# A change to a kernel

A Trainium2 kernel in raw Bass. Each change is traced through the code before it is run; then its result is given, and at the end why.

## The inputs

From the reference program:

~~~python
kernel_name = 'mk_vit_tower_d1_tok_img256_r4_f797e7'
~~~

The reference program's inputs, by name, type and shape:

~~~text
x: float32 [64, 1, 96, 96]
L0_tok_conv_w: float32 [4, 1, 2, 2]
L0_tok_conv_b: float32 [4]
L0_tok_wq: float32 [64, 64]
L0_tok_bq: float32 [64]
L0_tok_wk: float32 [64, 64]
L0_tok_bk: float32 [64]
L0_tok_wv: float32 [64, 64]
L0_tok_bv: float32 [64]
L0_tok_wo: float32 [64, 64]
L0_tok_bo: float32 [64]
L0_attn_nu_log: float32 [64]
L0_attn_theta_log: float32 [64]
L0_attn_gamma_log: float32 [64]
L0_attn_B_re: float32 [64, 64]
L0_attn_B_im: float32 [64, 64]
L0_attn_C_re: float32 [64, 64]
L0_attn_C_im: float32 [64, 64]
L0_ffn_ln1_w: float32 [64]
L0_ffn_ln2_w: float32 [64]
L0_ffn_wq: float32 [64, 64]
L0_ffn_wk: float32 [32, 64]
L0_ffn_wv: float32 [32, 64]
L0_ffn_wo: float32 [64, 64]
L0_ffn_router_w: float32 [8, 64]
L0_ffn_w1: float32 [8, 170, 64]
L0_ffn_w2: float32 [8, 64, 170]
L0_ffn_w3: float32 [8, 170, 64]
~~~

## The kernel

This version passes the check below. Parts that the changes do not touch are left out, as marked.

~~~python
import numpy as np
from contextlib import ExitStack
import concourse.bass as bass
from concourse import mybir
D = 64
S = 144
IMAGES = 64
SIDE = 96
PAIRS = 4
GROUPS = IMAGES // (2 * PAIRS)
ROUNDS = GROUPS // 2
# ... lines 12 to 17 stand in the diff
HP = 32
NE, HID = 8, 170
EH = NE * HID
TILES = -(-EH // 128)
CHUNKS = 3
CW = 2 * W // CHUNKS
QW = CW // 2
# ... lines 25 to 31 stand in the diff
    c = np.zeros((128, C_END), f)
    c[:, C_ID:C_ID + 128] = np.eye(128, dtype=f)
    for p in range(2):
        c[64 * p:64 * p + 64, C_AVG + 64 * p:C_AVG + 64 * p + 64] = 1.0 / D
    c[:, C_CEN:C_CEN + 128] = c[:, C_ID:C_ID + 128] - c[:, C_AVG:C_AVG + 128]
    for h in range(8):
        c[16 * h:16 * h + 16, C_HM + h] = HD ** -0.5
    inv = 1.0 / 10000.0 ** (np.arange(0, HD, 2, dtype=f) / HD)
    fr = np.outer(np.arange(S, dtype=f), inv)
    emb = np.concatenate([fr, fr], -1)
# ... lines 42 to 49 stand in the diff
    s = np.zeros((40, EH), f)
    for e in range(NE):
        s[e, e * HID:(e + 1) * HID] = 1.0
        s[32 + e, e * HID:(e + 1) * HID] = 1.0
    return c, s
def vit_tower(nc, x, conv_w, conv_b, wq, bq, wk, bk, wv, bv, wo, bo, nu_log, theta_log, gamma_log,
# ... lines 56 to 58 left out
    ALU, ACT, AX = mybir.AluOpType, mybir.ActivationFunctionType, mybir.AxisListType
    PI = float(np.pi)
    ctx = ExitStack()
    with ctx:
        def sb(name, shape, dt=fp32):
            return ctx.enter_context(nc.sbuf_tensor(name, shape, dt))
        class Count:
            def __init__(self, name, per):
                self.sem, self.per = ctx.enter_context(nc.semaphore(name)), per
            def at(self, r, n, st=0):
                return r * (2 * self.per) + st * self.per + n
        def one(name):
            return ctx.enter_context(nc.semaphore(name))
        cst = sb("cst", [128, C_END])
        ident = cst[:, C_ID:C_ID + 128]
        avg = cst[:, C_AVG:C_AVG + 128]
        centre = cst[:, C_CEN:C_CEN + 128]
# ... lines 76 to 85 stand in the diff
        k_rot = sb("k_rot", [128, 128])
        w1h, w1l = sb("w1h", [128, EH], f32r), sb("w1l", [128, EH], f32r)
        w3h, w3l = sb("w3h", [128, EH], f32r), sb("w3l", [128, EH], f32r)
        sel = sb("sel", [128, EH], f32r)
        w2t = sb("w2t", [128, TILES, D])
# ... lines 91 to 103 left out
        def both(name, shape, dt=fp32):
            return [sb(f"{name}{st}", shape, dt) for st in range(2)]
# ... lines 106 to 108 left out
        t4 = both("t4", [128, 4, W])
        km = both("km", [128, 8, W])
        kbd = both("kbd", [128, PAIRS, 2, S])
        h1 = both("h1", [128, W])
        h2 = both("h2", [128, W])
        xl = both("xl", [128, W])
# ... lines 115 to 126 stand in the diff
        ot = both("ot", [TC, NTC, 128])
        wrow = both("wrow", [128, 2 * W], f32r)
        xs = both("xs", [128, 2 * W], f32r)
        sg = sb("sg", [128, 2, CW])
        tg = sb("tg", [128, 2, CW])
        hh = sb("hh", [128, 3, CW])
        zin = [t[:, 0:2] for t in km]
        z = [t[:, 2:4] for t in km]
        ab = [t[:, 4:6] for t in km]
        xn = [t[:, 6] for t in km]
        xf = [t[:, 7] for t in km]
        qf = [t[:, 2] for t in km]
        xr = [t[:, :] for t in h1]
# ... lines 140 to 145 stand in the diff
        raw3 = kmf[0][:, RW:2 * RW].rearrange("q (k r c) -> q k r c", k=TILES, r=2)
        raw2 = kmf[0][0:D, 2 * RW:2 * RW + EH]
        raw = kmf[1][:, 0:NR * 128].rearrange("q (a b) -> q a b", a=NR)
        w_full = kmf[1][:, NR * 128:NR * 128 + 1024].rearrange("q (a b) -> q a b", a=2)
        rot_t = kmf[1][:, NR * 128 + 1024:NR * 128 + 1024 + S]
        sel_raw = t4[0][:, :, :].rearrange("q k w -> q (k w)")[0:40, 0:EH]
        PS = ctx.enter_context(nc.psum_tensor("PS", [128, 8, 512], fp32))
        s_zero, s_cst, s_col, s_raw = one("s_zero"), one("s_cst"), one("s_col"), one("s_raw")
# ... lines 154 to 157 left out
        s_dset, s_aset, s_pset = one("s_dset"), one("s_aset"), one("s_pset")
# ... lines 159 to 164 left out
        (s_s1, s_m1, s_d1, s_e1, s_t1, s_pt1, s_o1, s_r1, s_h1) = (
            Count(n, U1) for n in ("s_s1", "s_m1", "s_d1", "s_e1", "s_t1", "s_pt1", "s_o1", "s_r1", "s_h1"))
        s_h1b = Count("s_h1b", 1)
        norms = [{k: Count(f"s_{k}{n}", 1) for k in ("cen", "sq", "var", "ln", "rs", "nx")} for n in range(4)]
        s_b, s_rm, s_ra, s_sc = Count("s_b", 2), Count("s_rm", 4), Count("s_ra", 2), Count("s_sc", 2)
# ... lines 170 to 179 stand in the diff
        s_dup, s_xh, s_xl = Count("s_dup", 1), Count("s_xh", 1), Count("s_xl", 1)
        s_wt, s_wh, s_wl = Count("s_wt", 1), Count("s_wh", 1), Count("s_wl", 1)
        N = 2 * CHUNKS * TILES
        s_g, s_u, s_wb, s_sg, s_tg, s_hh, s_yo = (
            Count(n, N // 2) for n in ("s_g", "s_u", "s_wb", "s_sg", "s_tg", "s_hh", "s_yo"))
# ... lines 185 to 190 left out
            return halves(st, k).rearrange("q a (i s) -> q a i s", s=S)
        def pair_up(ap):
            return ap.rearrange("q (a w) -> q a w", a=2)
        def per_token(t):
# ... lines 195 to 200 stand in the diff
                (V_GA, gamma_log), (V_L1, ln1_w), (V_L2, ln2_w)]
        block = ctx.enter_context(nc.Block())
        @block.sync
        def _(sp):
            sp.dma_start(cst[:, :], consts).then_inc(s_cst, 16)
            sp.dma_start(sel_raw, experts).then_inc(s_cst, 16)
            for k, v in RAWV:
                for p in range(2):
                    sp.dma_start(col[64 * p:64 * p + 64, k:k + 1], v.rearrange("(d a) -> d a", a=1)).then_inc(s_col, 16)
            sp.dma_start(cw[:, :], conv_w.rearrange("c a i j -> (c a i j)").partition_broadcast(TC)).then_inc(s_col, 16)
            sp.dma_start(cb[:, :], conv_b.partition_broadcast(TC)).then_inc(s_col, 16)
            sp.wait_ge(s_zero, 1)
            for p in range(2):
                for k, m in ((R_WQ, wq), (R_WK, wk), (R_WO, wo), (R_WV, wv), (R_BRE, B_re), (R_BIM, B_im),
                             (R_CRE, C_re), (R_CIM, C_im), (R_WQ2, wq2)):
                    sp.dma_start(raw[64 * p:64 * p + 64, k, 64 * p:64 * p + 64], m).then_inc(s_raw, 16)
                for h in range(NH):
                    kv = h // (NH // NKV)
                    r = 64 * p + HD * h
                    sp.dma_start(raw[r:r + HD, R_WK2, 64 * p:64 * p + 64], wk2[HD * kv:HD * kv + HD, :]).then_inc(s_raw, 16)
                for kv in range(NKV):
# ... lines 222 to 229 stand in the diff
                for r in range(2):
                    sp.dma_start(t[:, 0:TILES - 1, r, :], f[0:full, :].rearrange("(k q) c -> q k c", q=128)).then_inc(s_rex, 16)
                    sp.dma_start(t[0:EH - full, TILES - 1, r, :], f[full:EH, :]).then_inc(s_rex, 16)
            sp.dma_start(raw2.rearrange("f (e h) -> f e h", e=NE), w2.rearrange("e f h -> f e h")).then_inc(s_rex, 16)
# ... lines 234 to 261 left out
        def _(pool):
# ... lines 263 to 272 left out
            with pool.Fori(0, ROUNDS) as r:
# ... lines 274 to 279 left out
                for st in range(2):
                    t = t4[st]
                    pool.wait_ge(s_rb.sem, s_rb.at(r, 2, st))
                    nc.gpsimd.tensor_tensor(ab[st][:, 0], t[:, 0], t[:, 1], ALU.subtract).then_inc(s_rc.sem, 1)
                    pool.wait_ge(s_rb.sem, s_rb.at(r, 4, st))
                    nc.gpsimd.tensor_tensor(ab[st][:, 1], t[:, 2], t[:, 3], ALU.add).then_inc(s_rc.sem, 1)
                for n, dst in enumerate((q2, k2)):
                    for st in range(2):
                        t = t4[st]
                        pool.wait_ge(s_rp.sem, r * 8 + 4 * n + 2 * st + 2)
                        nc.gpsimd.tensor_tensor(dst[st][:, :], t[:, 2 * n], t[:, 2 * n + 1], ALU.add).then_inc(s_rq.sem, 1)
                for st in range(2):
                    pool.wait_ge(s_h3.sem, s_h3.at(r, 2 * PAIRS))
                    nc.gpsimd.tensor_tensor(h2[st][:, :], h2[st][:, :], h3[st][:, :], ALU.add).then_inc(s_h23.sem, 1)
        @block.scalar
        def _(act):
            A = nc.scalar.activation
            chain = [0]
            def link(ins):
                chain[0] += 1
                ins.then_inc(s_ach, 1)
                act.wait_ge(s_ach, chain[0])
# ... lines 302 to 308 stand in the diff
            A(lam[:, :], tmp[:, 0:1], ACT.Exp, scale=-1.0).then_inc(s_lin, 1)
            A(tmp[:, 1:2], col[:, V_TH:V_TH + 1], ACT.Exp).then_inc(s_lin, 1)
            A(gam[:, :], col[:, V_GA:V_GA + 1], ACT.Exp).then_inc(s_gam, 1)
            act.wait_ge(s_ang, 1)
            A(ang[:, 6:7], ang[:, 4:5], ACT.Sin).then_inc(s_sin, 1)
            A(ang[:, 7:8], ang[:, 5:6], ACT.Sin).then_inc(s_sin, 1)
            with act.Fori(0, ROUNDS) as r:
                nc.scalar.preload_act_table_set("natural_log_exp_and_others")
                for st in range(2):
                    act.wait_ge(s_img[st], r * 32 + 32)
                    iv = img[st][:, :].rearrange("q (i a j b) -> q i a j b", i=4, a=2, b=2)
                    for c in range(CH):
                        A(y[st][:, c, :].rearrange("q (i j) -> q i j", i=4), iv[:, :, 0, :, 0], ACT.Identity,
                          bias=cb[:, c:c + 1], scale=cw[:, 4 * c:4 * c + 1]).then_inc(s_cv0.sem, 1)
                for st in range(2):
                    for c in range(CH):
                        act.wait_ge(s_ft.sem, s_ft.at(r, 1 + c // 2, st))
                        src = PS[:, 4 * st + c // 2, (c % 2) * 144:(c % 2) * 144 + 144].rearrange("q (k i b) -> q k i b", k=3, i=PAIRS)
                        dst = xf[st].rearrange("q (i c b k) -> q c k i b", i=PAIRS, c=CH, k=3)[:, c]
                        A(dst, src, ACT.Copy).then_inc(s_xe.sem, 1)
                for st in range(2):
                    act.wait_ge(s_q.sem, s_q.at(r, 1, st))
# ... lines 331 to 347 stand in the diff
                for st in range(2):
                    act.wait_ge(s_h1.sem, s_h1.at(r, 2 * U1 - 1 + st))
                    A(h1[st][:, :], h1[st][:, :], ACT.Identity, bias=bvo[:, 0:1]).then_inc(s_h1b.sem, 1)
                def norm(n, e):
                    s = norms[n]
                    before = {0: s["cen"], 1: s["cen"], 2: norms[1]["nx"], 3: s_h3}[n]
                    for st in range(2):
                        if n == 3:
                            act.wait_ge(s_h3.sem, s_h3.at(r, 2 * PAIRS - 1 + st))
                        else:
                            act.wait_ge(before.sem, before.at(r, 1, st))
                        if n < 2:
                            A(pair_up(sq[st]), halves(st, 0), ACT.Square).then_inc(s["sq"].sem, 1)
                        else:
                            A(sq[st], (xl if n == 2 else h3)[st][:, :], ACT.Square).then_inc(s["sq"].sem, 1)
                    for st in range(2):
                        act.wait_ge(s["var"].sem, s["var"].at(r, 1, st))
                        A(pair_up(rstd[st]), halves(st, 2), ACT.Ln, bias=eps[:, e:e + 1]).then_inc(s["ln"].sem, 1)
                        act.wait_ge(s["ln"].sem, s["ln"].at(r, 1, st))
                        A(rstd[st], rstd[st], ACT.Exp, scale=-0.5).then_inc(s["rs"].sem, 1)
                norm(0, 0)
                norm(1, 0)
                norm(2, 1)
                for st in range(2):
                    act.wait_ge(s_rq.sem, r * 4 + 2 + st + 1)
# ... lines 373 to 404 stand in the diff
                    A(re[st][:, :, :], rl[st][:, :, :], ACT.Exp).then_inc(s_re.sem, 1)
                    act.wait_ge(s_dup.sem, s_dup.at(r, 1, st))
                    A(xs[st][:, :].rearrange("q (c w) -> q c w", c=CHUNKS), PS[:, 4 * st + 1:4 * st + 4, 0:CW],
                      ACT.Copy).then_inc(s_xh.sem, 1)
                for st in range(2):
                    act.wait_ge(s_wt.sem, s_wt.at(r, 1, st))
                    A(wrow[st][0:40, :].rearrange("q (c w) -> q c w", c=CHUNKS), PS[0:40, 4 * st + 1:4 * st + 4, 0:CW],
                      ACT.Copy).then_inc(s_wh.sem, 1)
                for n in range(N):
# ... lines 414 to 417 left out
                    A(sg[0:m, n % 2], PS[0:m, n % 2, 0:CW], ACT.Silu).then_inc(s_sg.sem, 1)
                for st in range(2):
                    act.wait_ge(s_ot.sem, s_ot.at(r, 1, st))
                    act.wait_ge(s_out[st], r * 32 + 1)
                    A(ot[st][:, :, :].rearrange("q (a c) e -> q a (c e)", a=2), PS[0:TC, 2 * st:2 * st + 2, 0:CW],
                      ACT.Copy).then_inc(s_oe.sem, 1)
        @block.vector
        def _(dve):
            V = nc.vector
            chain = [0]
            def link(ins):
                chain[0] += 1
# ... lines 430 to 436 stand in the diff
            dve.wait_ge(s_lin, 2)
            link(V.tensor_copy(ang[:, 0:1], tmp[:, 1:2]))
            link(V.tensor_scalar_add(ang[:, 1:2], ang[:, 0:1], PI / 2))
            link(V.tensor_scalar(ang[:, 2:4], ang[:, 0:2], 1 / (2 * PI), 12582912.0, ALU.mult, ALU.add))
# ... lines 441 to 473 left out
            for k, dst in ((R_WQ2, q_rot), (R_WK2, k_rot)):
                a = wt[:, k, :].rearrange("q (h r j) -> q h r j", r=2, j=HD // 2)
                b = dst[:, :].rearrange("q (h r j) -> q h r j", r=2, j=HD // 2)
                V.tensor_scalar(b[:, :, 0], a[:, :, 1], -1.0, None, ALU.mult).then_inc(s_dset, 1)
                V.tensor_copy(b[:, :, 1], a[:, :, 0]).then_inc(s_dset, 1)
            for j, (wh, wl) in enumerate(((w1h, w1l), (w3h, w3l))):
                for k in range(3):
# ... lines 481 to 486 left out
                    V.tensor_tensor(wl[:, lo:hi_], w, wh[:, lo:hi_].bitcast(fp32), ALU.subtract).then_inc(s_ev, 1)
            for k, (b, t0, t1) in enumerate(((1, 0, 8), (2, 8, TILES))):
                dve.wait_ge(s_tr, 10 + k)
                full = t1 if t1 < TILES else TILES - 1
                V.tensor_copy(w2t[:, t0:full, :].rearrange("q a b -> q (a b)"), PS[:, b, 0:D * (full - t0)]).then_inc(s_dset, 1)
                if full < t1:
                    m = rows(full)
# ... lines 494 to 499 stand in the diff
                    iv = img[st][:, :].rearrange("q (i a j b) -> q i a j b", i=4, a=2, b=2)
                    for t in range(1, 4):
                        for c in range(CH):
                            if t == 1:
# ... lines 504 to 507 left out
                            V.scalar_tensor_tensor(out=yc, in0=iv[:, :, t // 2, :, t % 2], scalar=cw[:, 4 * c + t:4 * c + t + 1],
                                                   in1=yc, op0=ALU.mult, op1=ALU.add).then_inc(s_cv.sem, 1)
                for st in range(2):
                    dve.wait_ge(s_k.sem, s_k.at(r, 1, st))
                    for p in range(2):
                        q = slice(64 * p, 64 * p + 64)
                        V.tensor_scalar(kbd[st][q, :, p, :].rearrange("q (a i) s -> q a i s", a=2), psum_quads(st, 0)[q],
                                        col[q, V_BK:V_BK + 1], None, ALU.add).then_inc(s_ke.sem, 1)
                def attn1_close(w):
# ... lines 517 to 519 left out
                    V.reciprocal(rc[st][:, 0:HS], b[:, HS:2 * HS]).then_inc(s_r1.sem, 1)
# ... lines 521 to 536 left out
                def scale(n, dst):
                    s = norms[n]
                    for st in range(2):
                        dve.wait_ge(s["rs"].sem, s["rs"].at(r, 1, st))
                        src = halves(st, 0) if n < 2 else pair_up((xl if n == 2 else h3)[st][:, :])
                        V.tensor_tensor(pair_up(dst[st]), src, pair_up(rstd[st]), ALU.mult).then_inc(s["nx"].sem, 1)
                scale(0, xn)
                for st in range(2):
                    dve.wait_ge(s_b.sem, s_b.at(r, 2, st))
                    re_in, im_in = psum_quads(st, 0), psum_quads(st, 2)
                    for k, (v, c) in enumerate(((re_in, rot_cos), (im_in, rot_sin), (im_in, rot_cos), (re_in, rot_sin))):
                        V.tensor_tensor(quads(t4[st][:, k]), v, per_token(c[:, :]), ALU.mult).then_inc(s_rm.sem, 1)
                for st in range(2):
                    for k in range(2):
                        dve.wait_ge(s_ra.sem, s_ra.at(r, k + 1, st))
                        V.tensor_tensor_scan(z[st][:, k], decay[:, :], zin[st][:, k], 0.0, ALU.mult, ALU.add).then_inc(s_sc.sem, 1)
                    for k, (j, c) in enumerate(((0, rot_cos), (1, rot_sin), (0, rot_sin), (1, rot_cos))):
                        dve.wait_ge(s_sc.sem, s_sc.at(r, 2, st))
                        V.tensor_tensor(quads(t4[st][:, k]), quads(z[st][:, j]), per_token(c[:, :]), ALU.mult).then_inc(s_rb.sem, 1)
                for st in range(2):
                    dve.wait_ge(s_y.sem, s_y.at(r, 1, st))
                    V.tensor_tensor(pair_up(h2[st][:, :]), pair_up(h1[st][:, :]), halves(st, 0), ALU.add).then_inc(s_h2.sem, 1)
                scale(1, [t[:, :] for t in xl])
                scale(2, xr)
                for n, s in enumerate((s_q2, s_k2)):
                    for st in range(2):
# ... lines 563 to 604 stand in the diff
                def route(st):
                    def wide(k):
                        return rm[st][:, k, :].unsqueeze(2).broadcast_to(full)
                    step = [0]
# ... lines 609 to 648 left out
                def finish(c):
# ... lines 650 to 654 left out
                    V.tensor_tensor(h2[st][:, t], h2[st][:, t], PS[:, 6 + c % 2, 0:QW], ALU.add).then_inc(s_h4.sem, 1)
                for n in range(N):
# ... lines 657 to 661 left out
                    V.tensor_tensor(tg[0:m, n % 2], sg[0:m, n % 2], PS[0:m, 2 + n % 2, 0:CW], ALU.mult).then_inc(s_tg.sem, 1)
# ... lines 663 to 666 left out
                    V.tensor_tensor(hh[0:m, n % 3], tg[0:m, n % 2], PS[0:m, 4 + n % 2, 0:CW], ALU.mult).then_inc(s_hh.sem, 1)
                    if n % TILES == 3 and n > TILES:
                        finish(n // TILES - 1)
                finish(2 * CHUNKS - 1)
        @block.tensor
# ... lines 672 to 678 stand in the diff
                if k % 4 == 3:
                    last.then_inc(s_tr, 1)
            pe.wait_ge(s_rex, 9 * 16)
            for j, src in enumerate((raw1, raw3)):
                for k in range(TILES):
# ... lines 684 to 687 left out
                    last = nc.tensor.transpose(PS[:, (3 + n) % 8, (k % 4) * 128:(k % 4) * 128 + m],
                                               src[0:m, k].rearrange("q r c -> q (r c)"), ident[0:m, 0:m])
                    if k % 4 == 3 or k == TILES - 1:
                        last.then_inc(s_tr, 1)
            pe.wait_ge(s_ev, 3)
            for k in range(TILES):
                m = rows(k)
                last = nc.tensor.transpose(PS[0:m, 1 + k // 8, (k % 8) * D:(k % 8 + 1) * D], raw2[:, 128 * k:128 * k + m],
                                           ident[0:D, 0:D])
# ... lines 697 to 705 stand in the diff
            def product(st, k, w, src, sem):
                for a in range(2):
                    last = mm(PS[:, 4 * st + k + a, 0:HW], w, part(src, a), start=True, stop=True)
                if sem is not None:
                    last.then_inc(sem.sem, 1)
            with pe.Fori(0, ROUNDS) as r:
                for st in range(2):
                    pe.wait_ge(s_cv.sem, s_cv.at(r, 12, st))
                    for c in range(CH):
                        for k in range(3):
                            for p in range(2):
                                o = (c % 2) * 144 + k * 48
                                last = mm(PS[64 * p:64 * p + 64, 4 * st + c // 2, o:o + 48], y[st][:, c, 64 * k:64 * k + 64],
                                          ident[0:TC, 48 * p:48 * p + 48], start=True, stop=True)
                        if c % 2:
                            last.then_inc(s_ft.sem, 1)
# ... lines 722 to 725 left out
                for st in range(2):
                    pe.wait_ge(s_qe.sem, s_qe.at(r, 1, st))
                    for n in range(2 * PAIRS):
                        last = mm(PS[0:HS, 4 * st + 2 + n // 4, (n % 4) * 128:(n % 4 + 1) * 128], xf[st][:, n * HS:(n + 1) * HS],
# ... lines 730 to 739 left out
                def turn1(w):
                    st = w % 2
                    pe.wait_ge(s_e1.sem, s_e1.at(r, w + 1))
                    if w >= 2:
                        pe.wait_ge(s_pt1.sem, s_pt1.at(r, w - 1))
                    for k in range(4):
                        last = nc.tensor.transpose(PS[0:HS, 4 * st + 1, k * HS:(k + 1) * HS], pb[st][:, k * HS:(k + 1) * HS],
                                                   ident[0:HS, 0:HS])
                    last.then_inc(s_t1.sem, 1)
                def value1(w):
# ... lines 750 to 752 left out
                        pe.wait_ge(s_ve.sem, s_ve.at(r, 1, st))
                    pe.wait_ge(s_pt1.sem, s_pt1.at(r, w + 1))
                    if w >= 2:
                        pe.wait_ge(s_h1.sem, s_h1.at(r, w - 1))
# ... lines 757 to 765 stand in the diff
                score1(1)
                for w in range(2 * U1):
                    turn1(w)
                    if w + 2 < 2 * U1:
# ... lines 770 to 788 left out
                for st in range(2):
                    pe.wait_ge(s_rc.sem, s_rc.at(r, 2, st))
                    for a in range(2):
                        mm(PS[:, 4 * st + a, 0:HW], wt[:, R_CRE, :], part(ab[st][:, 0], a), start=True, stop=False)
                        last = mm(PS[:, 4 * st + a, 0:HW], wt[:, R_CIM, :], part(ab[st][:, 1], a), start=False, stop=True)
                    last.then_inc(s_y.sem, 1)
# ... lines 795 to 797 left out
                for st in range(2):
                    pe.wait_ge(norms[2]["nx"].sem, norms[2]["nx"].at(r, 1, st))
                    product(st, 0, wt[:, R_WQ2, :], xr[st], None)
                    product(st, 2, q_rot[:, :], xr[st], s_q2)
                for st in range(2):
                    pe.wait_ge(s_rp.sem, r * 8 + 2 * st + 2)
                    product(st, 0, wt[:, R_WK2, :], xr[st], None)
# ... lines 805 to 876 stand in the diff
                    for c in range(NTC):
                        last = mm(PS[0:TC, 4 * st, c * 2 * NE:(c + 1) * 2 * NE], flat[st][:, c * TC:(c + 1) * TC],
                                  wt[:, R_RT, 0:2 * NE], start=True, stop=True)
                    last.then_inc(s_rt.sem, 1)
                    for q in range(CHUNKS):
                        for p in range(2):
                            last = mm(PS[:, 4 * st + 1 + q, p * QW:(p + 1) * QW], cst[:, C_DUP + 128 * p:C_DUP + 128 * p + 128],
                                      flat[st][:, q * QW:(q + 1) * QW], start=True, stop=True)
                    last.then_inc(s_dup.sem, 1)
                for st in range(2):
                    pe.wait_ge(s_xl.sem, s_xl.at(r, 1, st))
                    for q in range(CHUNKS):
                        for p in range(2):
                            for c in range(2):
                                o = p * QW + c * TC
                                last = mm(PS[0:40, 4 * st + 1 + q, o:o + TC], wtok[st][:, (2 * q + c) * 2 + p, :],
                                          ident[0:TC, 0:TC], start=True, stop=True)
                    last.then_inc(s_wt.sem, 1)
                pe.wait_ge(s_wl.sem, s_wl.at(r, 2))
                def second(n):
# ... lines 897 to 901 left out
                    for p in range(2):
                        last = mm(PS[64 * p:64 * p + 64, 6 + c % 2, 0:QW], w2t[0:m, k, :], hh[0:m, n % 3, p * QW:(p + 1) * QW],
# ... lines 904 to 926 left out
                for st in range(2):
                    for c in range(NTC):
                        pe.wait_ge(s_h4.sem, s_h4.at(r, CHUNKS * st + c // 2 + 1))
                        last = nc.tensor.transpose(PS[0:TC, 2 * st + c // 3, (c % 3) * 128:(c % 3 + 1) * 128],
# ... lines 931 to 952 left out
~~~

## The check

Each version is built for the chip and then run in the instruction-level simulator with its race detector on. The run must end, and the outputs must be finite and agree with the reference within bounds. A version can fail by a data race, a semaphore race, a deadlock, NaN or inf, wrong values, a read of memory that it has not written, or a refusal by the build. The simulator fills memory that was never written with NaN and refuses most reads of bytes that still belong to an earlier tile. The race detector takes semaphore waits and drains, with what follows from them, as order. Queue order serves between TensorE's matmuls and transposes, except in the row-tile case below; on another engine it does not order a compute instruction's write after an earlier compute instruction's read, whatever the distance. It also counts as data races, when nothing orders them, two engines on one PSUM bank and 32-partition quadrant, reads included; two matmuls from different row tiles of one tiling mode into one bank and quadrant; and two Pool instructions in which different Q7 cores both read or both write the same 16 partitions, the cores being counted from each operand's start partition. A wait on an engine's compute instruction covers its earlier compute instructions. Most reads of SBUF or PSUM bytes last written under another tensor's name are refused, padding included.

## Change 1, to the kernel above

~~~diff
--- before.py
+++ after.py
@@ -12,6 +12,8 @@
 W = PAIRS * S
 HW = W // 2
 HS = S // 2
+QA = 128
+QB = S - QA
 BANDS = SIDE // 8
 CH = 4
 NH, NKV, HD = 4, 2, 16
@@ -25,7 +27,7 @@
 TC = 96
 NTC = W // TC
 C_ID, C_AVG, C_CEN, C_HM, C_ROPE, C_PRI, C_NEG = 0, 128, 256, 384, 392, 680, 688
-C_DUP = C_NEG + HS
+C_DUP = C_NEG + S
 C_END = C_DUP + 256
 def constants():
     f = np.float32
@@ -42,8 +44,9 @@
     c[:, C_ROPE:C_ROPE + S] = np.tile(np.cos(emb).T, (8, 1))
     c[:, C_ROPE + S:C_ROPE + 2 * S] = np.tile(np.sin(emb).T, (8, 1))
     c[:, C_PRI:C_PRI + NE] = np.arange(NE, 0, -1)
-    t = np.arange(HS)
-    c[:HS, C_NEG:C_NEG + HS] = np.where(t[None, :] > t[:, None], -1e30, 0.0)
+    t = np.arange(QA)
+    c[:, C_NEG:C_NEG + QA] = np.where(t[None, :] > t[:, None], -1e30, 0.0)
+    c[:, C_NEG + QA:C_NEG + S] = np.where(t[None, :QB] > t[:, None] % QB, -1e30, 0.0)
     for p in range(2):
         for r in range(2):
             c[64 * p:64 * p + 64, C_DUP + 128 * p + 64 * r:C_DUP + 128 * p + 64 * r + 64] = np.eye(D, dtype=f)
@@ -76,10 +79,10 @@
         rope_cos = cst[:, C_ROPE:C_ROPE + S]
         rope_sin = cst[:, C_ROPE + S:C_ROPE + 2 * S]
         ident_b = sb("ident_b", [128, 128], bf16)
-        neg_b = sb("neg_b", [HS, HS], bf16)
+        neg_b = sb("neg_b", [128, S], bf16)
         ones = sb("ones", [HS, D])
-        NR = 13
-        (R_WQ, R_WK, R_WO, R_BRE, R_BIM, R_CRE, R_CIM, R_WQ2, R_WK2, R_WV2, R_WO2, R_RT, R_WV) = range(NR)
+        NR = 14
+        (R_WQ, R_WK, R_WO, R_BRE, R_BIM, R_CRE, R_CIM, R_WQ2, R_WK2, R_WV2, R_WO2, R_RT, R_WO3, R_WV) = range(NR)
         wt = sb("wt", [128, NR - 1, 128])
         wvo = sb("wvo", [128, 128])
         q_rot = sb("q_rot", [128, 128])
@@ -115,12 +118,12 @@
         h3 = both("h3", [128, W])
         q2 = both("q2", [128, W])
         k2 = both("k2", [128, W])
-        vt = both("vt", [HS, 2 * PAIRS, 128])
+        vt = both("vt", [128, 2 * PAIRS, 128])
         nm = both("nm", [HS, 4])
-        pb = both("pb", [HS, 3 * S])
-        pt = both("pt", [HS, 3 * S])
-        rc = both("rc", [128, S])
-        on = both("on", [128, S])
+        pb = both("pb", [HS, 2 * S])
+        pt = both("pt", [128, 4 * QA])
+        rc = both("rc", [128, HS])
+        ex = both("ex", [128, 2, 3, 4])
         rl, re, rk, rs1, rs2, rt = (both(n, [TC, NT, NE]) for n in ("rl", "re", "rk", "rs1", "rs2", "rt"))
         rm = both("rm", [TC, 6, NT])
         wtok = both("wtok", [TC, NT, 40])
@@ -140,6 +143,9 @@
         sq = [t[:, 0] for t in t4]
         rstd = [t[:, 1] for t in t4]
         flat = [t[:, 2] for t in t4]
+        pw = [(t[:, 0, 0:4 * QA], t[:, 3, 0:4 * QA]) for t in t4]
+        qt = [t[:, 1, 0:4 * QA] for t in t4]
+        on = [t[:, 2, 0:2 * S] for t in t4]
         kmf = [t[:, :, :].rearrange("q h w -> q (h w)") for t in km]
         RW = TILES * 2 * D
         raw1 = kmf[0][:, 0:RW].rearrange("q (k r c) -> q k r c", k=TILES, r=2)
@@ -170,10 +176,12 @@
         s_rb, s_rc, s_y, s_h2 = Count("s_rb", 4), Count("s_rc", 2), Count("s_y", 1), Count("s_h2", 1)
         s_q2, s_k2, s_rp, s_rq, s_km = Count("s_q2", 1), Count("s_k2", 1), Count("s_rp", 4), Count("s_rq", 2), Count("s_km", 8)
         s_v2, s_v2e = Count("s_v2", 1), Count("s_v2e", 1)
-        U2 = PAIRS * 4
-        (s_s2, s_e2, s_t2, s_pt2, s_o2) = (Count(n, U2) for n in ("s_s2", "s_e2", "s_t2", "s_pt2", "s_o2"))
-        s_m2, s_d2 = Count("s_m2", 2 * U2), Count("s_d2", 2 * U2)
-        s_l2, s_r2, s_on, s_at = (Count(n, 2 * PAIRS) for n in ("s_l2", "s_r2", "s_on", "s_at"))
+        KINDS = 3
+        U2 = PAIRS * KINDS
+        s_qt = Count("s_qt", 1)
+        (s_s2, s_m2, s_e2, s_i2, s_n2, s_t2, s_pt2, s_o2) = (
+            Count(n, U2) for n in ("s_s2", "s_m2", "s_e2", "s_i2", "s_n2", "s_t2", "s_pt2", "s_o2"))
+        s_on, s_at = Count("s_on", PAIRS), Count("s_at", PAIRS)
         s_h3, s_h23 = Count("s_h3", PAIRS), Count("s_h23", 1)
         TOPK = 18
         s_rt, s_tk, s_re, s_wk = Count("s_rt", 1), Count("s_tk", TOPK), Count("s_re", 1), Count("s_wk", 2)
@@ -195,6 +203,8 @@
             return t.unsqueeze(1).unsqueeze(1).broadcast_to([128, 2, 2, S])
         def part(t, a):
             return t[:, a * HW:(a + 1) * HW]
+        def last_kind(w):
+            return 0 <= w < 2 * U2 and w // 2 % KINDS == KINDS - 1
         def rows(k):
             return min(128, EH - 128 * k)
         RAWV = [(V_BQ, bq), (V_BK, bk), (V_BV, bv), (V_BO, bo), (V_NU, nu_log), (V_TH, theta_log),
@@ -222,8 +232,9 @@
                     r = 64 * p + HP * kv
                     sp.dma_start(raw[r:r + HD, R_WV2, 64 * p:64 * p + 64], wv2[HD * kv:HD * kv + HD, :]).then_inc(s_raw, 16)
                 sp.dma_start(raw[NE * p:NE * p + NE, R_RT, 64 * p:64 * p + 64], router_w).then_inc(s_raw, 16)
-            sp.dma_start(raw[0:64, R_WO2, :].rearrange("f (h d) -> f h d", h=NH)[:, :, 0:HD],
-                         wo2.rearrange("f (h d) -> f h d", h=NH)).then_inc(s_raw, 16)
+                for j, k in enumerate((R_WO2, R_WO3)):
+                    sp.dma_start(raw[64 * p:64 * p + 64, k, 64 * p:64 * p + 64].rearrange("f (g d) -> f g d", g=NKV)[:, :, 0:HD],
+                                 wo2.rearrange("f (g r d) -> f r g d", g=NKV, r=2)[:, j]).then_inc(s_raw, 16)
             full = (TILES - 1) * 128
             for t, m in ((raw1, w1), (raw3, w3)):
                 f = m.rearrange("e h c -> (e h) c")
@@ -302,7 +313,7 @@
             act.wait_ge(s_cst, 32)
             act.wait_ge(s_pset, 10)
             A(ident_b[:, :], ident, ACT.Copy).then_inc(s_aset, 1)
-            A(neg_b[:, :], cst[0:HS, C_NEG:C_NEG + HS], ACT.Copy).then_inc(s_aset, 1)
+            A(neg_b[:, :], cst[:, C_NEG:C_NEG + S], ACT.Copy).then_inc(s_aset, 1)
             A(sel[0:40, :], sel_raw, ACT.Copy).then_inc(s_aset, 1)
             act.wait_ge(s_col, 20 * 16)
             link(A(tmp[:, 0:1], col[:, V_NU:V_NU + 1], ACT.Exp))
@@ -331,17 +342,17 @@
                     A(pair_up(qf[st]), halves(st, 2), ACT.Identity, bias=bq8[:, 0:1], scale=D ** -0.5).then_inc(s_qe.sem, 1)
                 for st in range(2):
                     act.wait_ge(s_v.sem, s_v.at(r, 1, st))
-                    A(vt[st][:, :, :].rearrange("q (a i) e -> q a (i e)", a=2), PS[0:HS, 4 * st + 2:4 * st + 4, :],
+                    A(vt[st][0:HS, :, :].rearrange("q (a i) e -> q a (i e)", a=2), PS[0:HS, 4 * st + 2:4 * st + 4, :],
                       ACT.Copy).then_inc(s_ve.sem, 1)
                 def attn1_out(w):
                     st = w % 2
                     act.wait_ge(s_t1.sem, s_t1.at(r, w + 1))
                     if w >= 2:
                         act.wait_ge(s_o1.sem, s_o1.at(r, w - 1))
-                    A(pt[st][:, 0:2 * S], PS[0:HS, 4 * st + 1, 0:2 * S], ACT.Copy).then_inc(s_pt1.sem, 1)
+                    A(pt[st][0:HS, 0:2 * S], PS[0:HS, 4 * st + 1, 0:2 * S], ACT.Copy).then_inc(s_pt1.sem, 1)
                 for w in range(2 * U1):
                     act.wait_ge(s_d1.sem, s_d1.at(r, w + 1))
-                    A(pb[w % 2][:, 0:2 * S], pb[w % 2][:, 0:2 * S], ACT.Exp).then_inc(s_e1.sem, 1)
+                    A(pb[w % 2][:, :], pb[w % 2][:, :], ACT.Exp).then_inc(s_e1.sem, 1)
                     if w >= 1:
                         attn1_out(w - 1)
                 attn1_out(2 * U1 - 1)
@@ -373,32 +384,40 @@
                     for h in range(8):
                         A(km[st][:, h, :], k2[st][:, :], ACT.Copy, scale=cst[:, C_HM + h:C_HM + h + 1]).then_inc(s_km.sem, 1)
                     act.wait_ge(s_v2.sem, s_v2.at(r, 1, st))
-                    A(vt[st][:, :, :].rearrange("q (a i) e -> q a (i e)", a=2), PS[0:HS, 4 * st:4 * st + 2, :],
+                    A(vt[st][:, 0:PAIRS, :].rearrange("q i e -> q (i e)"), PS[:, 4 * st, :], ACT.Copy)
+                    A(vt[st][0:QB, PAIRS:, :].rearrange("q i e -> q (i e)"), PS[0:QB, 4 * st + 1, :],
                       ACT.Copy).then_inc(s_v2e.sem, 1)
+                def attn2_exp(w):
+                    st, u = w % 2, w // 2
+                    b, p, e = PS[:, 4 * st + u % 2], pw[st][u % 2], ex[st][:, u % 2]
+                    act.wait_ge(s_m2.sem, s_m2.at(r, w + 1))
+                    if w >= 4:
+                        act.wait_ge(s_t2.sem, s_t2.at(r, w - 3))
+                        act.wait_ge(s_i2.sem, s_i2.at(r, w - 3))
+                    if u % KINDS < 2:
+                        for h in range(NH):
+                            t = slice(h * QA, (h + 1) * QA)
+                            last = A(p[:, t], b[:, t], ACT.Exp, bias=e[:, 0, h:h + 1], accum_out=e[:, 1, h:h + 1])
+                    else:
+                        last = A(p[:, 0:S], b[:, 0:S], ACT.Exp, bias=e[:, 0, 0:1], accum_out=e[:, 1, 0:1])
+                    last.then_inc(s_e2.sem, 1)
                 def attn2_out(w):
-                    st = w % 2
+                    st, u = w % 2, w // 2
                     act.wait_ge(s_t2.sem, s_t2.at(r, w + 1))
                     if w >= 2:
                         act.wait_ge(s_o2.sem, s_o2.at(r, w - 1))
-                    A(pt[st][:, :], PS[0:HS, 4 * st + 1, 0:3 * S], ACT.Copy).then_inc(s_pt2.sem, 1)
-                def attn2_recip(w):
-                    st = w % 2
-                    act.wait_ge(s_o2.sem, s_o2.at(r, 4 * (w // 2) + 3 + st))
+                    b = PS[:, 4 * st + 2]
+                    if u % KINDS < 2:
+                        A(pt[st][:, :], b, ACT.Copy).then_inc(s_pt2.sem, 1)
+                    else:
+                        A(pt[st][:, 0:QA], b[:, 0:QA], ACT.Copy)
+                        A(pt[st][0:QB, QA:2 * QA], b[0:QB, QA:2 * QA], ACT.Copy).then_inc(s_pt2.sem, 1)
+                for w in range(2 * U2):
+                    attn2_exp(w)
                     if w >= 2:
-                        act.wait_ge(s_on.sem, s_on.at(r, w - 1))
-                    A(rc[st][:, :], PS[:, 4 * st + 2, S:2 * S], ACT.Ln).then_inc(s_l2.sem, 1)
-                    act.wait_ge(s_l2.sem, s_l2.at(r, w + 1))
-                    A(rc[st][:, :], rc[st][:, :], ACT.Exp, scale=-1.0).then_inc(s_r2.sem, 1)
-                for w in range(2 * U2):
-                    act.wait_ge(s_d2.sem, s_d2.at(r, 2 * w + 2))
-                    A(pb[w % 2][:, :], pb[w % 2][:, :], ACT.Exp).then_inc(s_e2.sem, 1)
-                    if w >= 1:
-                        attn2_out(w - 1)
-                    if w % 4 >= 2 and w >= 6:
-                        attn2_recip(2 * ((w - 6) // 4) + w % 2)
+                        attn2_out(w - 2)
+                attn2_out(2 * U2 - 2)
                 attn2_out(2 * U2 - 1)
-                for st in range(2):
-                    attn2_recip(2 * (2 * PAIRS - 1) + st)
                 norm(3, 1)
                 for st in range(2):
                     act.wait_ge(s_tk.sem, s_tk.at(r, 2, st))
@@ -430,7 +449,7 @@
                 ins.then_inc(s_dch, 1)
                 dve.wait_ge(s_dch, chain[0])
             dve.wait_ge(s_col, 20 * 16)
-            dve.wait_ge(s_raw, 33 * 16)
+            dve.wait_ge(s_raw, 36 * 16)
             dve.wait_ge(s_gam, 1)
             for k in (R_BRE, R_BIM):
                 V.tensor_scalar(raw[:, k, :], raw[:, k, :], gam[:, 0:1], None, ALU.mult).then_inc(s_gam, 1)
@@ -494,6 +513,7 @@
                     V.tensor_copy(w2t[0:m, full, :], PS[0:m, b, D * (full - t0):D * (full - t0 + 1)]).then_inc(s_dset, 1)
             dve.wait_ge(s_tr, 12)
             V.tensor_copy(wvo[:, :], PS[:, 3, 0:128]).then_inc(s_dset, 1)
+            V.tensor_copy(wt[:, R_WO3, :], PS[:, 3, 256:384]).then_inc(s_dset, 1)
             V.tensor_scalar(bvo[:, :], PS[:, 3, 128:129], col[:, V_BO:V_BO + 1], None, ALU.add).then_inc(s_dset, 1)
             with dve.Fori(0, ROUNDS) as r:
                 for st in range(2):
@@ -563,42 +583,56 @@
                         dve.wait_ge(s.sem, s.at(r, 1, st))
                         for j, c in enumerate((rope_cos, rope_sin)):
                             V.tensor_tensor(quads(t4[st][:, 2 * n + j]), psum_quads(st, 2 * j), per_token(c), ALU.mult).then_inc(s_rp.sem, 1)
-                def attn2_close(w):
-                    st = w % 2
-                    dve.wait_ge(s_r2.sem, s_r2.at(r, w + 1))
-                    if w >= 2:
-                        dve.wait_ge(s_at.sem, s_at.at(r, w - 1))
-                    V.tensor_tensor(on[st][:, :], PS[:, 4 * st + 2, 0:S], rc[st][:, :], ALU.mult).then_inc(s_on.sem, 1)
+                hm = cst[:, C_HM:C_HM + 8].unsqueeze(1).unsqueeze(3).broadcast_to([128, PAIRS, 8, QB])
+                for st in range(2):
+                    dve.wait_ge(s_rq.sem, r * 4 + 2 + st + 1)
+                    q = q2[st][:, :].rearrange("q (i s) -> q i s", s=S)[:, :, QA:].unsqueeze(2).broadcast_to([128, PAIRS, 8, QB])
+                    V.tensor_tensor(qt[st].rearrange("q (i h s) -> q i h s", i=PAIRS, h=8), q, hm, ALU.mult).then_inc(s_qt.sem, 1)
+                def attn2_max(w):
+                    st, u = w % 2, w // 2
+                    b, e = PS[:, 4 * st + u % 2], ex[st][:, u % 2]
+                    dve.wait_ge(s_s2.sem, s_s2.at(r, w + 1))
+                    if w >= 4:
+                        dve.wait_ge(s_e2.sem, s_e2.at(r, w - 3))
+                    if u % KINDS < 2:
+                        V.tensor_reduce(e[:, 0, :], b.rearrange("q (h t) -> q h t", h=NH), AX.X, ALU.max, negate=True).then_inc(s_m2.sem, 1)
+                    else:
+                        V.tensor_reduce(e[:, 0, 0:1], b[:, 0:S], AX.X, ALU.max, negate=True).then_inc(s_m2.sem, 1)
+                def attn2_weights(w):
+                    st, u = w % 2, w // 2
+                    p, e = pw[st][u % 2], ex[st][:, u % 2]
+                    n = NH if u % KINDS < 2 else 1
+                    dve.wait_ge(s_e2.sem, s_e2.at(r, w + 1))
+                    V.reciprocal(e[:, 2, 0:n], e[:, 1, 0:n]).then_inc(s_i2.sem, 1)
+                    dve.wait_ge(s_i2.sem, s_i2.at(r, w + 1))
+                    if n > 1:
+                        v = p.rearrange("q (h t) -> q h t", h=NH)
+                        V.tensor_tensor(v, v, e[:, 2, :].unsqueeze(2).broadcast_to([128, NH, QA]), ALU.mult).then_inc(s_n2.sem, 1)
+                    else:
+                        V.tensor_scalar(p[:, 0:S], p[:, 0:S], e[:, 2, 0:1], None, ALU.mult).then_inc(s_n2.sem, 1)
+                def attn2_values(w):
+                    st, i = w % 2, w // 2 // KINDS
+                    n = 2 * i + st
+                    dve.wait_ge(s_o2.sem, s_o2.at(r, w + 1))
+                    if i >= 1:
+                        dve.wait_ge(s_at.sem, s_at.at(r, n - 1))
+                    V.tensor_copy(on[st], PS[:, 4 * st + 3, 0:2 * S]).then_inc(s_on.sem, 1)
                 def residual(w):
-                    st, i = w % 2, w // 2
-                    dve.wait_ge(s_at.sem, s_at.at(r, 4 * i + 3 + st))
+                    st, i = w % 2, w // 2 // KINDS
+                    dve.wait_ge(s_at.sem, s_at.at(r, 2 * i + st + 1))
                     t = slice(i * S, (i + 1) * S)
-                    V.tensor_tensor(h3[st][:, t], xl[st][:, t], PS[:, 4 * st + 3, 0:S], ALU.add).then_inc(s_h3.sem, 1)
-                for w in range(2 * U2):
-                    st = w % 2
-                    b = PS[0:HS, 4 * st]
-                    s0 = b[:, 0:S].rearrange("q (h t) -> q h t", h=2)
-                    s1 = b[:, S:3 * S].rearrange("q (h t) -> q h t", h=2)
-                    dve.wait_ge(s_s2.sem, s_s2.at(r, w + 1))
-                    V.tensor_reduce(nm[st][:, 0:2], s0, AX.X, ALU.max).then_inc(s_m2.sem, 1)
-                    V.tensor_reduce(nm[st][:, 2:4], s1, AX.X, ALU.max).then_inc(s_m2.sem, 1)
-                    if w >= 2:
-                        dve.wait_ge(s_t2.sem, s_t2.at(r, w - 1))
-                    dve.wait_ge(s_m2.sem, s_m2.at(r, 2 * w + 1))
-                    V.tensor_tensor(pb[st][:, 0:S].rearrange("q (h t) -> q h t", h=2), s0,
-                                    nm[st][:, 0:2].unsqueeze(2).broadcast_to([HS, 2, HS]), ALU.subtract).then_inc(s_d2.sem, 1)
-                    dve.wait_ge(s_m2.sem, s_m2.at(r, 2 * w + 2))
-                    V.tensor_tensor(pb[st][:, S:3 * S].rearrange("q (h t) -> q h t", h=2), s1,
-                                    nm[st][:, 2:4].unsqueeze(2).broadcast_to([HS, 2, S]), ALU.subtract).then_inc(s_d2.sem, 1)
-                    if w % 4 >= 2 and w >= 6:
-                        attn2_close(2 * ((w - 6) // 4) + w % 2)
-                    if w % 8 < 2 and w >= 16:
-                        residual(2 * ((w - 16) // 8) + w % 2)
-                for st in range(2):
-                    residual(2 * (PAIRS - 2) + st)
-                    attn2_close(2 * (2 * PAIRS - 1) + st)
-                for st in range(2):
-                    residual(2 * (PAIRS - 1) + st)
+                    V.tensor_tensor(h3[st][:, t], xl[st][:, t], PS[:, 4 * st + 3, 2 * S:3 * S], ALU.add).then_inc(s_h3.sem, 1)
+                attn2_max(0)
+                attn2_max(1)
+                for w in range(2 * U2 + 6):
+                    if w < 2 * U2:
+                        attn2_weights(w)
+                    if w + 2 < 2 * U2:
+                        attn2_max(w + 2)
+                    if last_kind(w - 2):
+                        attn2_values(w - 2)
+                    if last_kind(w - 5):
+                        residual(w - 5)
                 scale(3, flat)
                 full = [TC, NT, NE]
                 pri = cst[0:TC, C_PRI:C_PRI + NE].unsqueeze(1).broadcast_to(full)
@@ -672,7 +706,7 @@
         def _(pe):
             mm = nc.tensor.matmul
             pe.wait_ge(s_cst, 32)
-            pe.wait_ge(s_raw, 33 * 16)
+            pe.wait_ge(s_raw, 36 * 16)
             pe.wait_ge(s_gam, 3)
             for k in range(12):
                 last = nc.tensor.transpose(PS[:, k // 4, (k % 4) * 128:(k % 4 + 1) * 128], raw[:, k, :], ident)
@@ -697,9 +731,10 @@
                 if k in (7, TILES - 1):
                     last.then_inc(s_tr, 1)
             pe.wait_ge(s_ev, 4)
+            nc.tensor.transpose(PS[:, 3, 256:384], raw[:, R_WO3, :], ident)
             mm(PS[:, 3, 0:128], raw[:, R_WV, :], wt[:, R_WO, :], start=True, stop=True)
             mm(PS[:, 3, 128:129], wt[:, R_WO, :], col[:, V_BV:V_BV + 1], start=True, stop=True).then_inc(s_tr, 1)
-            pe.wait_ge(s_dset, 10)
+            pe.wait_ge(s_dset, 11)
             pe.wait_ge(s_aset, 3)
             pe.wait_ge(s_pset, 10)
             pe.wait_ge(s_ev, 9)
@@ -757,9 +792,9 @@
                     for j in range(2):
                         for th in range(2):
                             for p in range(2):
-                                lhs = ones[:, :] if j else vt[st][:, 2 * i + th, 64 * p:64 * p + 64]
+                                lhs = ones[:, :] if j else vt[st][0:HS, 2 * i + th, 64 * p:64 * p + 64]
                                 k = 2 * p + th
-                                last = mm(b[64 * p:64 * p + 64, j * HS:(j + 1) * HS], lhs, pt[st][:, k * HS:(k + 1) * HS],
+                                last = mm(b[64 * p:64 * p + 64, j * HS:(j + 1) * HS], lhs, pt[st][0:HS, k * HS:(k + 1) * HS],
                                           start=(th == 0), stop=(th == 1))
                     last.then_inc(s_o1.sem, 1)
                 score1(0)
@@ -805,72 +840,79 @@
                     product(st, 2, k_rot[:, :], xr[st], s_k2)
                 for st in range(2):
                     pe.wait_ge(s_rp.sem, r * 8 + 4 + 2 * st + 2)
-                    for n in range(2 * PAIRS):
-                        last = mm(PS[0:HS, 4 * st + n // 4, (n % 4) * 128:(n % 4 + 1) * 128], xr[st][:, n * HS:(n + 1) * HS],
-                                  wt[:, R_WV2, :], start=True, stop=True)
+                    for n, (t0, t1) in enumerate(((0, QA), (QA, S))):
+                        for i in range(PAIRS):
+                            last = mm(PS[0:t1 - t0, 4 * st + n, i * 128:(i + 1) * 128], xr[st][:, i * S + t0:i * S + t1],
+                                      wt[:, R_WV2, :], start=True, stop=True)
                     last.then_inc(s_v2.sem, 1)
                 def score2(w):
-                    st, v = w % 2, w // 2
-                    i, h0 = v // 4, 2 * (v % 4)
-                    b = PS[0:HS, 4 * st]
-                    if v == 0:
+                    st, u = w % 2, w // 2
+                    i, kind = u // KINDS, u % KINDS
+                    b = PS[:, 4 * st + u % 2]
+                    if u == 0:
                         pe.wait_ge(s_v2e.sem, s_v2e.at(r, 1, st))
+                    if u >= 2:
+                        pe.wait_ge(s_e2.sem, s_e2.at(r, w - 3))
+                    if u == 2:
+                        pe.wait_ge(s_qt.sem, s_qt.at(r, 1, st))
+                    if kind < 2:
+                        mm(b, q2[st][:, i * S:i * S + QA], km[st][:, NH * kind:NH * (kind + 1), i * S:i * S + QA], start=True, stop=False)
+                        mm(b, ident_b[:, :], neg_b[:, 0:QA].unsqueeze(1).broadcast_to([128, NH, QA]), start=False,
+                           stop=True).then_inc(s_s2.sem, 1)
                     else:
-                        pe.wait_ge(s_d2.sem, s_d2.at(r, 2 * w - 2))
-                    k = km[st]
-                    late = b[:, S:3 * S].rearrange("q (h t) -> q h t", h=2)
-                    mask = neg_b[:, :].unsqueeze(1).broadcast_to([HS, 2, HS])
-                    mm(b[:, 0:S], q2[st][:, i * S:i * S + HS], k[:, h0:h0 + 2, i * S:i * S + HS], start=True, stop=False)
-                    mm(b[:, 0:S], ident_b[0:HS, 0:HS], mask, start=False, stop=True)
-                    mm(late, q2[st][:, i * S + HS:(i + 1) * S], k[:, h0:h0 + 2, i * S:(i + 1) * S], start=True, stop=False)
-                    mm(late[:, :, HS:S], ident_b[0:HS, 0:HS], mask, start=False, stop=True).then_inc(s_s2.sem, 1)
+                        mm(b[:, 0:S], qt[st][:, i * QA:(i + 1) * QA], k2[st][:, i * S:(i + 1) * S], start=True, stop=False)
+                        mm(b[:, QA:S], ident_b[:, :], neg_b[:, QA:S], start=False, stop=True).then_inc(s_s2.sem, 1)
                 def turn2(w):
-                    st = w % 2
-                    pe.wait_ge(s_e2.sem, s_e2.at(r, w + 1))
+                    st, u = w % 2, w // 2
+                    b, p = PS[:, 4 * st + 2], pw[st][u % 2]
+                    pe.wait_ge(s_n2.sem, s_n2.at(r, w + 1))
                     if w >= 2:
                         pe.wait_ge(s_pt2.sem, s_pt2.at(r, w - 1))
-                    b, src = PS[0:HS, 4 * st + 1], pb[st]
-                    for h in range(2):
-                        for dst, s in ((h * S, h * HS), (h * S + HS, S + h * S), (2 * S + h * HS, S + h * S + HS)):
-                            last = nc.tensor.transpose(b[:, dst:dst + HS], src[:, s:s + HS], ident[0:HS, 0:HS])
+                    if u % KINDS < 2:
+                        for h in range(NH):
+                            last = nc.tensor.transpose(b[:, h * QA:(h + 1) * QA], p[:, h * QA:(h + 1) * QA], ident)
+                    else:
+                        nc.tensor.transpose(b[:, 0:QA], p[:, 0:QA], ident)
+                        last = nc.tensor.transpose(b[0:QB, QA:2 * QA], p[:, QA:S], ident)
                     last.then_inc(s_t2.sem, 1)
                 def value2(w):
-                    st, v = w % 2, w // 2
-                    i, p, kv = v // 4, v // 2 % 2, v % 2
-                    b = PS[:, 4 * st + 2]
+                    st, u = w % 2, w // 2
+                    i, kind = u // KINDS, u % KINDS
+                    b = PS[:, 4 * st + 3, 0:2 * S].rearrange("q (r s) -> q r s", r=2)
                     pe.wait_ge(s_pt2.sem, s_pt2.at(r, w + 1))
-                    if kv == 0 and v >= 2:
-                        pe.wait_ge(s_on.sem, s_on.at(r, 2 * (v // 2 - 1) + st + 1))
-                    e = slice(64 * p + HP * kv, 64 * p + HP * kv + HP)
-                    for j in range(2):
-                        for h in range(2):
-                            o = b[64 * kv + HP * h:64 * kv + HP * h + HP, j * S:(j + 1) * S]
-                            mm(o, ones[:, 0:HP] if j else vt[st][:, 2 * i, e], pt[st][:, h * S:(h + 1) * S], start=True, stop=False)
-                            last = mm(o[:, HS:S], ones[:, 0:HP] if j else vt[st][:, 2 * i + 1, e],
-                                      pt[st][:, 2 * S + h * HS:2 * S + (h + 1) * HS], start=False, stop=True)
+                    if kind == 0 and i >= 1:
+                        pe.wait_ge(s_on.sem, s_on.at(r, 2 * (i - 1) + st + 1))
+                    for p in range(2):
+                        for kv in range(NKV):
+                            e = slice(64 * p + HP * kv, 64 * p + HP * kv + HP)
+                            if kind == p:
+                                last = mm(b[e, :, 0:QA], vt[st][:, i, e], pt[st][:, 2 * QA * kv:2 * QA * (kv + 1)], start=True, stop=True)
+                            elif kind == 2:
+                                o = 2 * QB * (2 * p + kv)
+                                mm(b[e, :, QA:S], vt[st][:, i, e], pt[st][:, o:o + 2 * QB], start=True, stop=False)
+                                last = mm(b[e, :, QA:S], vt[st][0:QB, PAIRS + i, e], pt[st][0:QB, QA + o:QA + o + 2 * QB],
+                                          start=False, stop=True)
                     last.then_inc(s_o2.sem, 1)
                 def project2(w):
-                    st, b = w % 2, w // 2
-                    i, p = b // 2, b % 2
-                    pe.wait_ge(s_on.sem, s_on.at(r, w + 1))
-                    if p == 0 and i >= 1:
+                    st, i = w % 2, w // 2 // KINDS
+                    pe.wait_ge(s_on.sem, s_on.at(r, 2 * i + st + 1))
+                    if i >= 1:
                         pe.wait_ge(s_h3.sem, s_h3.at(r, 2 * (i - 1) + st + 1))
-                    mm(PS[64 * p:64 * p + 64, 4 * st + 3, 0:S], wt[:, R_WO2, 0:D], on[st][:, :], start=True,
-                       stop=True).then_inc(s_at.sem, 1)
-                score2(0)
-                score2(1)
-                for w in range(2 * U2):
-                    turn2(w)
-                    if w + 2 < 2 * U2:
-                        score2(w + 2)
-                    if w >= 1:
+                    for j, k in enumerate((R_WO2, R_WO3)):
+                        last = mm(PS[:, 4 * st + 3, 2 * S:3 * S], wt[:, k, :], on[st][:, j * S:(j + 1) * S], start=(j == 0),
+                                  stop=(j == 1))
+                    last.then_inc(s_at.sem, 1)
+                for w in range(4):
+                    score2(w)
+                for w in range(2 * U2 + 4):
+                    if w < 2 * U2:
+                        turn2(w)
+                    if w + 4 < 2 * U2:
+                        score2(w + 4)
+                    if 1 <= w <= 2 * U2:
                         value2(w - 1)
-                    if w % 4 < 2 and w >= 8:
-                        project2(2 * ((w - 8) // 4) + w % 2)
-                value2(2 * U2 - 1)
-                for b in (2 * PAIRS - 2, 2 * PAIRS - 1):
-                    for st in range(2):
-                        project2(2 * b + st)
+                    if last_kind(w - 4):
+                        project2(w - 4)
                 var(3)
                 for st in range(2):
                     pe.wait_ge(norms[3]["nx"].sem, norms[3]["nx"].at(r, 1, st))
~~~

### Trace

1. Hunks in order.
 - QA=128 and QB=16 are added. C_NEG widens to S columns, and C_DUP and C_END move with it. neg_b becomes [128, S].
 - NR goes to 14 with R_WO3=12 and R_WV=13.
 - vt, pb, pt and rc change shape. ex is new. pw, qt and on become views of t4.
 - Second-attention semaphores are recounted: U2 = 12, s_on and s_at per PAIRS.
 - The wo2 load becomes four DMAs, and the s_raw total goes from 33 to 36.
 - ACT gets attn2_exp and attn2_out. DVE gets the wt[:, R_WO3] copy, qt, attn2_max, attn2_weights, attn2_values and residual.
 - PE gets a transpose of R_WO3 into bank 3, s_dset 11, and new score2, turn2, value2 and project2.
 - PSUM per set: banks 4st and 4st+1 hold scores, 4st+2 transposes, and 4st+3 both values (columns 0..287) and projection (288..431).

2. Is the setup count right? One wo2 DMA is replaced by 2 p × 2 j = 4, so 33 − 1 + 4 = 36, matching both waits. One added DVE copy takes s_dset from 10 to 11. raw now needs 14·128 = 1792 columns, w_full 1024 and rot_t 144, which is 2960 of the 4608 in kmf[1]. The zero fill of raw lies in left-out lines.

3. Does the R_WO3 transpose collide in bank 3? Columns 256..383 lie apart from 0..128, and the DVE reads come after `dve.wait_ge(s_tr, 12)`, raised by the last matmul, after which PE work waits for s_dset 11. Each later start clears only bits, and nothing accumulates there. Closed.

4. Do the t4 views overwrite live data? qt is slab 1. Its writer waits `r * 4 + 2 + st + 1` on s_rq, which comes after Pool's q2 add (slabs 0,1) and its k2 add (slabs 2,3) for that set. pw uses slabs 0 and 3, and ACT has passed the same s_rq wait before its km work. on uses slab 2. flat (slab 2) is written by DVE in scale(3), after projection has been consumed through s_at and residual. The aliases are ordered.

5. Is exp safe against its buffers? For w=4 (u=2, buffer 0): max waits s_e2 ≥ 1, so exp(0) has read e[:,0]. exp waits s_t2 ≥ 1 and s_i2 ≥ 1, so turn2(0) has read p and reciprocal(0) has read the sums. score2(4) waits s_e2 ≥ 1, so exp(0) has left the bank; max(0) came before exp(0). For w=23 each index is 20 or 24 and all are reached. No gap.

6. Are the shapes and fills complete? Kinds 0 and 1 put 4·128 = 512 columns in a bank. Kind 2 uses qt columns (h, s) = 8·16 = 128 as the stationary operand. In value2, e is one 32-partition quadrant; kinds 0 and 1 fill columns 0..127 of each head, kind 2 fills 128..143, so all 128 partitions × 288 columns are written before `V.tensor_copy(on[st], ...)`. In kind 2 the start=False matmul directly follows its start=True in the same quadrant. In project2 j=1 directly follows j=0. The flags are sound.

7. Values against on: value2 with kind 0 and i≥1 waits s_on at 2(i−1)+st+1. For w=6 that is 1, raised by attn2_values(4), so the copy of image 0 has left bank 3 before value2(6) writes it. project2(4) also waits s_on 1. Closed for the copy.

8. Question: bank 4st+3 is also read by residual. What keeps PE out of it then? `PS[:, 4 * st + 3, 2 * S:3 * S]` is read by DVE on all four quadrants after s_at. Values of the next image land in the same bank. Only project2 waits on s_h3; value2 has no s_h3 wait.
 Take st=0, image 0. last_kind is true at 4, 5, 10, 11, 16, 17, 22, 23.
 PE trip 8: turn2(8), score2(12), value2(7), project2(4).
 PE trip 9: turn2(9), score2(13), value2(8), then project2(5).
 value2(8) has u=4, i=1, kind 1. It writes bank 3, partitions 64..127, after the wait s_pt2 ≥ 9.
 DVE trip 9: attn2_weights(9), attn2_max(11), residual(4), which reads bank 3.

9. Does some chain put residual(4) before value2(8)? s_pt2 ≥ 9 comes from attn2_out(8) on ACT trip 10, after exp(10). exp(10) needs s_m2 ≥ 11, from attn2_max(10) on DVE trip 8. attn2_out(8) needs s_t2 ≥ 9, hence weights(8), DVE trip 8, and s_o2 ≥ 7.
 PE's own earlier waits: turn2(9) needs s_n2 ≥ 10, from weights(9), which precedes residual(4) on DVE. score2(13) needs s_e2 ≥ 10, from exp(9), which needs attn2_max(9) of DVE trip 7. None reaches residual(4).
 In the other direction, residual(4) waits only s_at ≥ 1, raised by project2(4), which stands before value2(8). So DVE's read and PE's write are unordered: same bank 3, quadrants 2 and 3, disjoint columns. The Trainium skill's PSUM page says two engines on one bank and quadrant collide even at disjoint columns.

10. Does it repeat? For st=1, value2(9) at PE trip 10 follows turn2(10), needing weights(10), and residual(5) stands later in DVE trip 10: the same gap. For value2(10) in trip 11, turn2(11) needs weights(11), which follows residual(4), so that one is ordered. Later images repeat it at w=14, 15 and 20, 21.

11. Do the waits cycle? DVE trip 9 waits on s_at from PE trip 8, which needs only weights(8) and s_on from DVE trip 6. max(w+2) needs score2(w+2), issued two trips earlier. No hang appears.

12. Weighing: the counts, aliases and fills hold. The merging of values and projection in bank 4st+3 leaves residual unordered against the next image's kind-1 value matmuls on every schedule, which the detector counts as a bank conflict. The forecast is a data race.

Verdict before the run: it fails with a data race (chance of passing: 5 in 100).

### Result

The version failed with a data race.

~~~text
PsumBankConflict: PSUM bank conflict (core 0): DVE READ(PS) and the earlier PE WRITE(PS) both use PSUM bank 3, partitions 64-95, and nothing orders them: the earlier instruction is PE instruction #491 and engine DVE is only synchronized with PE instructions through #484.
Prior Instruction I-3491 :  PE Matmult wait:S[s_pt2]>=R[PE_tmp_3461] out=[dt.float32@PS_set+263680:[[4096, 32], [144, 2], [1, 128]]] in=[dt.float32@pt0_set:[[512, 128], [1, 256]], dt.float32@vt0_set+192:[[1024, 128], [1, 32]]] start_tensor_calc=True stop_tensor_calc=True tile_size=(128, 32) tile_position=(0, 64) 
Current Instruction I-1786 : DVE TensorTensor wait:S[s_at]>=R[DVE_tmp_1339] out=[dt.float32@h30_set:[[576, 128], [1, 144]]] in=[dt.float32@xl0_set:[[576, 128], [1, 144]], dt.float32@PS_set+1824:[[4096, 128], [1, 144]]] op=AluOpType.add  update:S[s_h3]++1
~~~

## Trying a fix

Steps 8 and 9 found it: PE #491 is `value2(8)` (`vt0_set+192`: image 1, partition 64), and the DVE read at `PS_set+1824` is `residual(4)`. A repair must supply an `s_h3` wait in every kind-1 `value2` with `i >= 1`, covering step 10's repeats.

~~~diff
--- before.py
+++ after.py
@@ -883,4 +883,6 @@
                     if kind == 0 and i >= 1:
                         pe.wait_ge(s_on.sem, s_on.at(r, 2 * (i - 1) + st + 1))
+                    if kind == 1 and i >= 1:
+                        pe.wait_ge(s_h3.sem, s_h3.at(r, 2 * (i - 1) + st + 1))
                     for p in range(2):
                         for kv in range(NKV):
~~~

The wait puts `residual(4)` before `value2(8)`, and kind 2 follows in PE order. Kind 0 precedes the projection that `residual` waits for. The new risk is a cycle: `residual(4)` needs `project2(4)` of PE trip 8 and `attn2_max(11)` needs `score2(11)` of trip 7, both issued before the wait in trip 9. Set 1 and later images shift alike. A fault hidden later in the round remains possible. Chance of passing: 88 in 100.

The patched version passed the check.

The run confirms that this one wait removes the reported conflict and adds no deadlock in the simulator; the patched version was not run on a chip. It cures the fault: kind-1 values no longer overlap the earlier image's residual read. The `s_h3` wait in `project2` is now redundant. The word "must" before the patch is too strong: any chain that puts `residual` before those matmuls would serve. In the cause, "partition 64" misreads `vt0_set+192`: 192 = 128 + 64 is image 1, column 64; the output starts at partition 64.

## Why change 1 failed

The deciding rule, from the check and the Trainium skill's PSUM page, covers one bank and quadrant even at disjoint columns. Before the change the values shared bank `4 * st + 2` only with their row sums, so the `s_h3` wait in `project2` covered the projection's bank. That page measures an error and wrong reads on trn2, so overlap on a chip would harm.

The trace in hindsight. The trace's forecast was right: steps 8 and 9 decided it and named the very pair that the run reported.

Step 8's "Only project2 waits on s_h3" holds for the PE alone: ACT also waits on it in `norm(3, 1)`, and Pool before its `h2` add.

Step 11's "needs only weights(8) and s_on" is false. PE trip 8 also holds `score2(12)`, which waits for `s_e2` ≥ 9, and `value2(7)`, which waits for `s_pt2` ≥ 8 and for `s_on` ≥ 2, raised by `attn2_values(5)` of DVE trip 7. The counts of `s_e2` and `s_pt2` come from ACT trips 8 and 9, fed by the DVE up to `attn2_max(9)` of trip 7, so the finding of no hang stands.

Step 2's zero fill rests on left-out lines. The failing run stopped before the repeats in step 10; the patched version waits at each of them and passed.

To carry over. When a change packs two products into one PSUM bank, check that every write of either product is ordered, before or after, against the other engines' reads of both, quadrant by quadrant, even where the columns are disjoint. A chain of waits serves as well as a direct one.
